# Bounding how many slot-table scatters the GpSimd queue keeps in flight during routing

A Trainium2 kernel in raw Bass, reviewed for correctness before it was run.

## The reference

~~~python
import numpy as np
import jax
import jax.numpy as jnp
def _softmax(x, axis=-1):
    return jax.nn.softmax(x, axis=axis)
def _gelu(x):
    return jax.nn.gelu(x, approximate=True)
def _silu(x):
    return jax.nn.silu(x)
def _sigmoid(x):
    return jax.nn.sigmoid(x)
def _layernorm(x, axis=-1, eps=1e-05):
    m = jnp.mean(x, axis=axis, keepdims=True)
    v = jnp.var(x, axis=axis, keepdims=True)
    return (x - m) / jnp.sqrt(v + eps)
def _scatter_add(tgt, idx, src, axis=0):
    return tgt.at[idx].add(src)
def _segment_sum(src, seg, n):
    return jax.ops.segment_sum(src, seg, n)
kernel_name = 'mk_seq_postln_d1_jaxref_r4_19c1e3'
def setup_inputs(seed: int=0):
    np.random.seed(seed)
    _w = jnp.asarray
    def _L0_attn_setup():
        import jax, jax.numpy as jnp
        import numpy as np
        B, S, H_DIM = (2, 512, 512)
        N_HEADS, D_HEAD = (16, 128)
        key = jax.random.key(seed)
        k1, k2, k3 = jax.random.split(key, 3)
        x = jax.random.normal(k1, (B, S, H_DIM), dtype=jnp.float32)
        w_qkv = jax.random.normal(k2, (H_DIM, 3 * N_HEADS * D_HEAD), dtype=jnp.float32) * 0.02
        w_o = jax.random.normal(k3, (N_HEADS * D_HEAD, H_DIM), dtype=jnp.float32) * 0.02
        return {'x': x, 'w_qkv': w_qkv, 'w_o': w_o}
    _L0_attn_in = _L0_attn_setup()
    def _L0_ffn_setup():
        import math
        import jax, jax.numpy as jnp
        import numpy as np
        from jax import lax
        D = 512
        I = 256
        E = 32
        K = 4
        NG = 8
        TKG = 3
        NSH = 2
        SCALE = 2.5
        CF = 1.25
        B, S = (2, 512)
        def _router(x, router_w, e_bias):
            scores = jax.nn.sigmoid(x @ router_w.T)
            sc = scores + e_bias[None, :]
            T = x.shape[0]
            gs = sc.reshape(T, NG, E // NG)
            group_scores = lax.top_k(gs, 2)[0].sum(-1)
            _, gidx = lax.top_k(group_scores, TKG)
            gmask = jnp.zeros((T, NG), sc.dtype).at[jnp.arange(T)[:, None], gidx].set(1.0)
            smask = jnp.repeat(gmask, E // NG, axis=1)
            masked = jnp.where(smask > 0, sc, 0.0)
            _, topk_idx = lax.top_k(masked, K)
            topk_w = jnp.take_along_axis(scores, topk_idx, axis=1)
            topk_w = topk_w / (topk_w.sum(-1, keepdims=True) + 1e-20)
            topk_w = topk_w * SCALE
            return (topk_idx.astype(jnp.int32), topk_w)
        def _moe_forward(hidden_states, router_w, e_bias, W_gate, W_up, W_down, shared_gate, shared_up, shared_down):
            b, s, d = hidden_states.shape
            T = b * s
            C = int(math.ceil(CF * T / E))
            EC = E * C
            x = hidden_states.reshape(T, d)
            topk_idx, topk_w = _router(x, router_w, e_bias)
            expert_flat = topk_idx.reshape(-1)
            w_flat = topk_w.reshape(-1)
            tok_flat = jnp.repeat(jnp.arange(T, dtype=jnp.int32), K)
            sort_ix = jnp.argsort(expert_flat)
            e_sorted = expert_flat[sort_ix]
            tok_s = tok_flat[sort_ix]
            w_s = w_flat[sort_ix]
            counts = jnp.zeros(E, jnp.int32).at[e_sorted].add(1)
            group_start = jnp.concatenate([jnp.zeros(1, jnp.int32), jnp.cumsum(counts)[:-1].astype(jnp.int32)])
            pos = jnp.arange(T * K, dtype=jnp.int32) - group_start[e_sorted]
            valid = pos < C
            dest = e_sorted * C + jnp.where(valid, pos, 0)
            slots_token = jnp.zeros(EC, jnp.int32).at[dest].add(jnp.where(valid, tok_s, 0))
            slots_w = jnp.zeros(EC, w_s.dtype).at[dest].add(jnp.where(valid, w_s, 0.0))
            Xp = x[slots_token].reshape(E, C, d)
            G = jnp.einsum('ecd,edi->eci', Xp, W_gate)
            U = jnp.einsum('ecd,edi->eci', Xp, W_up)
            Y = jnp.einsum('eci,eid->ecd', jax.nn.silu(G) * U, W_down)
            Yf = Y.reshape(EC, d) * slots_w[:, None]
            out = jnp.zeros((T, d), x.dtype).at[slots_token].add(Yf)
            shared = jax.nn.silu(x @ shared_gate.T) * (x @ shared_up.T) @ shared_down.T
            return (out + shared).reshape(b, s, d)
        key = jax.random.key(seed)
        ks = jax.random.split(key, 8)
        def rn(k, shape, scale=0.02):
            return jax.random.normal(k, shape, jnp.float32) * scale
        return {'hidden_states': jax.random.normal(ks[0], (B, S, D), jnp.float32), 'router_w': rn(ks[1], (E, D)), 'e_bias': jnp.zeros((E,), jnp.float32), 'W_gate': rn(ks[2], (E, D, I)), 'W_up': rn(ks[3], (E, D, I)), 'W_down': rn(ks[4], (E, I, D)), 'shared_gate': rn(ks[5], (I * NSH, D)), 'shared_up': rn(ks[6], (I * NSH, D)), 'shared_down': rn(ks[7], (D, I * NSH))}
    _L0_ffn_in = _L0_ffn_setup()
    _d = {'L0_attn_x': _L0_attn_in['x'], 'L0_attn_w_qkv': _L0_attn_in['w_qkv'], 'L0_attn_w_o': _L0_attn_in['w_o'], 'L0_ffn_router_w': _L0_ffn_in['router_w'], 'L0_ffn_e_bias': _L0_ffn_in['e_bias'], 'L0_ffn_W_gate': _L0_ffn_in['W_gate'], 'L0_ffn_W_up': _L0_ffn_in['W_up'], 'L0_ffn_W_down': _L0_ffn_in['W_down'], 'L0_ffn_shared_gate': _L0_ffn_in['shared_gate'], 'L0_ffn_shared_up': _L0_ffn_in['shared_up'], 'L0_ffn_shared_down': _L0_ffn_in['shared_down']}
    _x0 = _d['L0_attn_x']
    _d['L0_attn_x'] = jax.random.normal(jax.random.fold_in(jax.random.key(seed), 1), (4, 1024, 512), dtype=_x0.dtype)
    del _x0
    return _d
def reference(L0_attn_x, L0_attn_w_qkv, L0_attn_w_o, L0_ffn_router_w, L0_ffn_e_bias, L0_ffn_W_gate, L0_ffn_W_up, L0_ffn_W_down, L0_ffn_shared_gate, L0_ffn_shared_up, L0_ffn_shared_down):
    def _L0_attn_ref(x, w_qkv, w_o):
        import jax, jax.numpy as jnp
        import numpy as np
        B, S, H_DIM = (2, 512, 512)
        N_HEADS, D_HEAD = (16, 128)
        b, s, _ = x.shape
        qkv = jnp.einsum('bsh,hf->bsf', x, w_qkv)
        qkv = qkv.reshape(b, s, 3, N_HEADS, D_HEAD)
        q, k, v = (qkv[:, :, 0], qkv[:, :, 1], qkv[:, :, 2])
        q = q.transpose(0, 2, 1, 3)
        k = k.transpose(0, 2, 1, 3)
        v = v.transpose(0, 2, 1, 3)
        scores = jnp.einsum('bhqd,bhkd->bhqk', q, k) / jnp.sqrt(jnp.float32(D_HEAD))
        probs = jax.nn.softmax(scores, axis=-1)
        values = jnp.einsum('bhqk,bhkd->bhkd', probs, v)
        values = values.transpose(0, 2, 1, 3).reshape(b, s, N_HEADS * D_HEAD)
        out = jnp.einsum('bsf,fh->bsh', values, w_o)
        return out
    def _L0_ffn_ref(hidden_states, router_w, e_bias, W_gate, W_up, W_down, shared_gate, shared_up, shared_down):
        import math
        import jax, jax.numpy as jnp
        import numpy as np
        from jax import lax
        D = 512
        I = 256
        E = 32
        K = 4
        NG = 8
        TKG = 3
        NSH = 2
        SCALE = 2.5
        CF = 1.25
        B, S = (2, 512)
        def _router(x, router_w, e_bias):
            scores = jax.nn.sigmoid(x @ router_w.T)
            sc = scores + e_bias[None, :]
            T = x.shape[0]
            gs = sc.reshape(T, NG, E // NG)
            group_scores = lax.top_k(gs, 2)[0].sum(-1)
            _, gidx = lax.top_k(group_scores, TKG)
            gmask = jnp.zeros((T, NG), sc.dtype).at[jnp.arange(T)[:, None], gidx].set(1.0)
            smask = jnp.repeat(gmask, E // NG, axis=1)
            masked = jnp.where(smask > 0, sc, 0.0)
            _, topk_idx = lax.top_k(masked, K)
            topk_w = jnp.take_along_axis(scores, topk_idx, axis=1)
            topk_w = topk_w / (topk_w.sum(-1, keepdims=True) + 1e-20)
            topk_w = topk_w * SCALE
            return (topk_idx.astype(jnp.int32), topk_w)
        def _moe_forward(hidden_states, router_w, e_bias, W_gate, W_up, W_down, shared_gate, shared_up, shared_down):
            b, s, d = hidden_states.shape
            T = b * s
            C = int(math.ceil(CF * T / E))
            EC = E * C
            x = hidden_states.reshape(T, d)
            topk_idx, topk_w = _router(x, router_w, e_bias)
            expert_flat = topk_idx.reshape(-1)
            w_flat = topk_w.reshape(-1)
            tok_flat = jnp.repeat(jnp.arange(T, dtype=jnp.int32), K)
            sort_ix = jnp.argsort(expert_flat)
            e_sorted = expert_flat[sort_ix]
            tok_s = tok_flat[sort_ix]
            w_s = w_flat[sort_ix]
            counts = jnp.zeros(E, jnp.int32).at[e_sorted].add(1)
            group_start = jnp.concatenate([jnp.zeros(1, jnp.int32), jnp.cumsum(counts)[:-1].astype(jnp.int32)])
            pos = jnp.arange(T * K, dtype=jnp.int32) - group_start[e_sorted]
            valid = pos < C
            dest = e_sorted * C + jnp.where(valid, pos, 0)
            slots_token = jnp.zeros(EC, jnp.int32).at[dest].add(jnp.where(valid, tok_s, 0))
            slots_w = jnp.zeros(EC, w_s.dtype).at[dest].add(jnp.where(valid, w_s, 0.0))
            Xp = x[slots_token].reshape(E, C, d)
            G = jnp.einsum('ecd,edi->eci', Xp, W_gate)
            U = jnp.einsum('ecd,edi->eci', Xp, W_up)
            Y = jnp.einsum('eci,eid->ecd', jax.nn.silu(G) * U, W_down)
            Yf = Y.reshape(EC, d) * slots_w[:, None]
            out = jnp.zeros((T, d), x.dtype).at[slots_token].add(Yf)
            shared = jax.nn.silu(x @ shared_gate.T) * (x @ shared_up.T) @ shared_down.T
            return (out + shared).reshape(b, s, d)
        return _moe_forward(hidden_states, router_w, e_bias, W_gate, W_up, W_down, shared_gate, shared_up, shared_down)
    x = L0_attn_x
    x = _layernorm(x + _L0_attn_ref(x, L0_attn_w_qkv, L0_attn_w_o), axis=-1)
    x = _layernorm(x + _L0_ffn_ref(x, L0_ffn_router_w, L0_ffn_e_bias, L0_ffn_W_gate, L0_ffn_W_up, L0_ffn_W_down, L0_ffn_shared_gate, L0_ffn_shared_up, L0_ffn_shared_down), axis=-1)
    return x
_drawn_inputs = setup_inputs
def setup_inputs(seed=0):
    import zlib
    import numpy as np
    out = dict(_drawn_inputs(seed))
    spreads = {'L0_ffn_e_bias': (0.0, 0.327)}
    factors = {'L0_ffn_router_w': 2.972,
     'L0_ffn_W_gate': 2.773,
     'L0_ffn_W_up': 2.702,
     'L0_ffn_W_down': 2.709}
    for name, (base, spread) in spreads.items():
        noise = np.random.default_rng([zlib.crc32(name.encode()), seed]).standard_normal(out[name].shape)
        drawn = base * np.exp(spread * noise) if base else spread * noise
        out[name] = jnp.asarray(drawn.astype(out[name].dtype))
    for name, factor in factors.items():
        out[name] = (out[name] * factor).astype(out[name].dtype)
    return out
~~~

## The kernel before

This version passed the check below.

Parts that the change does not touch are left out, as marked.

~~~python
from contextlib import ExitStack
import concourse.bass as bass
from concourse import mybir
F32 = mybir.dt.float32
F32R = mybir.dt.float32r
U32 = mybir.dt.uint32
BF16 = mybir.dt.bfloat16
ALU = mybir.AluOpType
ACT = mybir.ActivationFunctionType
AX_X = mybir.AxisListType.X
P = 128
NB = 512
HI, LO = 0, 1
PASSES = ((HI, HI), (HI, LO), (LO, HI))
class Since:
    def __init__(self, eng):
        self.eng = eng
    def wait_ge(self, sem, value):
        if not (isinstance(value, int) and value <= 0):
            self.eng.wait_ge(sem, value)
def attention(nc, norm1, x, xT, w_qkv, w_o, y):
    B, S, D = x.shape
    F = w_o.shape[0]
    DH = 128
    H = F // DH
    M = B * H
    C = D // P
    T = S // P
    HALVES = S // NB
    PAIRS = M // 2
    PB = H // 2
    SCALE = float(DH) ** -0.5
    Q, K, V = range(3)
    G = 3 * HALVES
    assert T == 8 and HALVES == 2 and PB == T and C == 4
    with ExitStack() as ctx:
        def sb(name, shape, dt=F32):
            return ctx.enter_context(nc.sbuf_tensor(name, shape, dt))
        def sem(name):
            return ctx.enter_context(nc.semaphore(name))
# ... lines 41 to 60 left out
        W_AFTER = (0, T // 2 - 1, T - 3)
# ... lines 62 to 65 left out
        p_s = ctx.enter_context(nc.psum_tensor("p_s", [P, 2, S], F32))
        p_g = ctx.enter_context(nc.psum_tensor("p_g", [P, 2, NB], F32))
        p_o = ctx.enter_context(nc.psum_tensor("p_o", [P, 2, NB], F32))
# ... lines 69 to 194 left out
        @block.gpsimd
        def _(pool):
            on_pool = Since(pool)
            def lo_w(m, r):
                on_pool.wait_ge(act_w, 3 * m + r + 1)
                pool.tensor_tensor(w_sb[:, LO, r], w_raw[:, r], rounded(w_sb[:, HI, r]), ALU.subtract)\
                    .then_inc(pool_w, 1)
            def lo_wo(m, r):
                on_pool.wait_ge(act_wo, m + 1)
                pool.tensor_tensor(wo_sb[:, r, LO], wo_raw[:, r], rounded(wo_sb[:, r, HI]), ALU.subtract)\
                    .then_inc(pool_wo, 1)
            def lo_x(k):
                on_pool.wait_ge(act_x, k + 1)
                par, at = x_piece(k)
                for c in range(C):
                    ins = pool.tensor_tensor(xt_part(par, LO, c, at, P), x_raw[:, 0, c],
                                             rounded(xt_part(par, HI, c, at, P)), ALU.subtract)
                ins.then_inc(pool_x, 1)
# ... lines 213 to 227 left out
            for m in range(2):
                for r in range(3):
                    lo_w(m, r)
            pairs(pool, pair)
            lo_wo(M - 2, 0)
            lo_wo(M - 1, 1)
# ... lines 234 to 470 left out
                                        start=(r == 0 and (a, b) == PASSES[0]),
                                        stop=(r == 1 and (a, b) == PASSES[-1]))
                ins.then_inc(pe_o, 1)
            def pair(i, more_x=True):
                for s in range(2):
                    n = 2 * i + s
                    batch_par = ((i + s) >> 3) & 1
                    for t in range(T):
                        scores(n, s, t)
                        if t == 0 and not (is_last(i) and s == 1):
                            on_pe.wait_ge(pool_x, T * (((i + s) >> 3) + 1))
                        if t < G and not (is_last(i) and s == 1):
                            project(n + 1, 1 - s, t, batch_par)
                        if t == 2 and not (is_first(i) and s == 0):
                            if not is_first(i):
                                on_pe.wait_ge(dve_y, T * (i - 1) if s == 0 else T * (i - 1) + 4)
                            spread(n - 1)
                        if t >= 6 and not is_first(i):
                            if t == 6:
                                on_pe.wait_ge(dve_v, 2 * n)
                            out_tile(i, 4 * s + 2 * (t - 6))
                            out_tile(i, 4 * s + 2 * (t - 6) + 1)
            for g in range(G):
                if g < 2:
                    on_pe.wait_ge(pool_x, T // 2 * (g + 1))
                project(0, 0, g, 0)
            pe.wait_ge(dve_1, 2)
            pair(0)
            pair(1)
            with pe.Fori(2, PAIRS - 1) as i:
                pair(i)
            pair(PAIRS - 1)
            pe.wait_ge(dve_y, T * (PAIRS - 1))
            spread(M - 1)
            pe.wait_ge(dve_v, 2 * M)
            for j in range(T):
                if j in (4, 5):
                    pe.wait_ge(dve_y, T * (PAIRS - 1) + j - 1)
                out_tile(PAIRS, j)
class Chain:
    def __init__(self, eng, sem):
        self.eng, self.sem, self.n = eng, sem, 0
    def then(self, ins):
        ins.then_inc(self.sem, 1)
        self.n += 1
    def settle(self):
        self.eng.wait_ge(self.sem, self.n)
    def settle_idle(self, spare):
        self.settle()
        self.eng.memset(spare, 0.0)
    def step(self, ins):
        self.then(ins)
        self.settle()
RSQRT_SEED = 0x5F3759DF
NEWTON = 3
def ln_rsqrt(dve, link, eps, var, v, g, a):
    link.step(dve.tensor_scalar(v, var, eps, None, ALU.add))
    link.step(dve.tensor_scalar(a.bitcast(U32), v.bitcast(U32), 1, None, ALU.logical_shift_right))
    link.step(dve.tensor_scalar(g.bitcast(U32), a.bitcast(U32), -1.0, float(RSQRT_SEED), ALU.mult, ALU.add))
    for _ in range(NEWTON):
        link.step(dve.scalar_tensor_tensor(out=a, in0=g, scalar=-0.5, in1=g, op0=ALU.mult, op1=ALU.mult))
        link.step(dve.tensor_tensor(a, a, v, ALU.mult))
        link.step(dve.scalar_tensor_tensor(out=g, in0=a, scalar=1.5, in1=g, op0=ALU.add, op1=ALU.mult))
KEPT = []
class Norm1:
    EPS = 1e-5
    def __init__(self, nc, ctx, D):
        self.stack = ExitStack()
        def sb(name, shape, dt=F32):
            return self.stack.enter_context(nc.sbuf_tensor(name, shape, dt))
        def sem(name):
            return self.stack.enter_context(nc.semaphore(name))
        self.TT = TT = NB // P
        self.y = [sb("y_even", [P, TT, D])]
        self.x2 = [sb("x2_even", [P, TT, D])]
        self.bn = sb("bn", [P, TT, 6])
        self.mv = sb("mv", [P, TT, 2])
        self.small = sb("small", [P, 3, TT])
        self.spare = sb("spare", [P, 1])
        self.in_y = [sem(f"in_yb{q}") for q in range(2)]
        self.ln_c = sem("ln_c")
        self.dve_ln = sem("dve_ln")
        KEPT.append(self)
    def load(self, sp, y, c, par):
        y_v = y.rearrange("(c j p) d -> p c j d", p=P, j=self.TT)
        sp.dma_start(self.y[par][:], y_v[:, bass.ds(c, 1)].rearrange("p o j d -> p (o j) d"))\
            .then_inc(self.in_y[par], 16)
    def turn(self, dve, c):
        self.link = Chain(dve, self.ln_c)
    def read(self, dve, c, par):
        on_dve = Since(dve)
        on_dve.wait_ge(self.in_y[par], 16)
        for j in range(self.TT):
            self.link.then(dve.bn_stats(self.bn[:, j], self.y[par][:, j]))
        self.link.settle_idle(self.spare[:])
        for j in range(self.TT):
            self.link.then(dve.bn_aggr(self.mv[:, j], self.bn[:, j]))
        self.link.settle()
    def scale(self, dve):
        ln_rsqrt(dve, self.link, self.EPS, self.mv[:, :, 1], self.small[:, 0], self.small[:, 1], self.small[:, 2])
    def write(self, dve, par, tiles):
        for j in tiles:
            dve.tensor_scalar(self.x2[par][:, j], self.y[par][:, j], self.mv[:, j, 0:1], self.small[:, 1, j:j + 1],
                              ALU.subtract, ALU.mult).then_inc(self.dve_ln, 1)
class Handover:
    def __init__(self, nc, ctx, E, D, I, C_SLOTS):
        self.c_slots = C_SLOTS
def route_and_share(nc, norm1, ready, y, router_wT, e_bias, gate_T, up_T, down_T, weights, x2, acc, table, C_SLOTS):
    norm1.routing = (y, router_wT, e_bias, (gate_T, up_T, down_T), x2, table)
def experts(nc, ready, weights, x2, acc, C_SLOTS):
    KEPT[-1].experts = (weights, C_SLOTS)
def last_norm(nc, acc, out):
    norm1 = KEPT.pop()
    with norm1.stack:
        after_attention(nc, norm1, acc, out)
def after_attention(nc, norm1, acc, out):
    y, router_wT, e_bias, shared_w, x2, table = norm1.routing
    weights, C_SLOTS = norm1.experts
    N, D = y.shape
    E = router_wT.shape[1]
    I = shared_w[0].shape[1]
    IE = weights[0].shape[2]
    KC, IC, EC = D // P, I // P, IE // P
    TT = NB // P
    TURNS = N // NB
    TOPK, NG, TKG, GE, ROUTED = 4, 8, 3, E // 8, 2.5
    HALF = C_SLOTS // 2
    COLS = 2 * E
    NOBODY = 2.0 * N
    RING = 4
    GU = 2 * KC * IE
    WORDS = GU + EC * D
    assert KC == 4 and IC == 4 and EC == 2 and GE == 4 and TURNS == 8
    EARLY = (0, 2, 4, 6, 7)
    LATE = (1, 3, 5)
    PARTS_OF = {0: 0, 2: 1, 4: 0, 6: 1, 7: 0, 1: 0, 3: 1, 5: 0}
    X2_OF = {0: (0, 0), 2: (1, 0), 4: (0, 1), 6: (1, 1), 1: (2, 0), 3: (2, 1), 5: (2, 2), 7: (2, 3)}
    with ExitStack() as ctx:
        def sb(name, shape, dt=F32):
            return ctx.enter_context(nc.sbuf_tensor(name, shape, dt))
        def ps(name, shape):
            return ctx.enter_context(nc.psum_tensor(name, shape, F32))
        def sem(name):
            return ctx.enter_context(nc.semaphore(name))
        def rounded(tile):
            return tile.bitcast(F32)
        s_sb = sb("s_sb", [P, 2, 3, KC, I], F32R)
        parts = sb("x_parts", [P, 2, 2, KC, NB], F32R)
        hb = sb("hb", [P, 2, IC, NB], F32R)
        ehb = sb("ehb", [P, 2, 2, EC * C_SLOTS], F32R)
        wd_sb = parts[:, 1].rearrange("p a k t -> p (a k t)")\
            .rearrange("p (q a k d) -> p q a k d", q=2, a=2, k=EC)
        own = sb("raw_own", [P, 2, WORDS])
        arena = sb("arena", [P, 5, TT * D])
        assert 2 * WORDS == 3 * KC * I == 3 * TT * D
        s_raw = own[:].rearrange("p a w -> p (a w)").rearrange("p (r k i) -> p r k i", r=3, k=KC)
        raw_more = arena[:, 0:3].rearrange("p a w -> p (a w)").rearrange("p (q w) -> p q w", q=2)
        def as_rows(tile):
            return tile.rearrange("p (j d) -> p j d", j=TT)
        y_buf = [norm1.y[0][:], as_rows(arena[:, 0])]
        x2_buf = [norm1.x2[0][:], as_rows(arena[:, 1]), as_rows(arena[:, 4])]
        xT_plain = arena[:, 2].rearrange("p (k t) -> p k t", k=KC)
        sg = arena[:, 3, 0:2 * NB].rearrange("p (f t) -> p f t", f=2)
        hf = arena[:, 3, 2 * NB:4 * NB].rearrange("p (f t) -> p f t", f=2)
        xg = norm1.y[0][0:HALF].rearrange("p (q h) d -> p q h d", q=2)
        yo = norm1.x2[0][0:HALF].rearrange("p (q h) d -> p q h d", q=2)
        x2_late = [as_rows(own[:, q, 0:TT * D]) for q in range(2)]
        out_rows = [as_rows(arena[:, 0]), as_rows(arena[:, 1]), as_rows(arena[:, 2]), norm1.y[0][:], norm1.x2[0][:],
                    as_rows(arena[:, 4])]
        exT = sb("exT", [P, 2, KC, C_SLOTS])
        esg = sb("esg", [P, 2, EC * C_SLOTS])
        ehf = sb("ehf", [P, 2, EC * C_SLOTS])
        slots = sb("slots", [HALF, 2 * E, 2])
        who = sb("who", [HALF, 2 * E], U32)
        ident = sb("ident", [P, P])
        r_raw = sb("r_raw", [P, KC, E])
        r_sb = sb("r_sb", [P, KC, 2, E], F32R)
        before = sb("before", [P, P], BF16)
        every = sb("every", [P, P], BF16)
        iota_e = sb("iota_e", [P, E])
        iota_g = sb("iota_g", [P, NG])
        bias = sb("bias", [P, E])
        empty = sb("empty", [P, COLS * HALF // P, 2])
        bn, mv, small, spare = norm1.bn, norm1.mv, norm1.small, norm1.spare
        n_scale = sb("n_scale", [P, 2, TT])
        n_shift = sb("n_shift", [P, 2, TT])
        o_scale = sb("o_scale", [P, TURNS, TT])
        o_shift = sb("o_shift", [P, TURNS, TT])
        logit = sb("logit", [P, TT, E])
        prob = sb("prob", [P, TT, E])
        sc = sb("sc", [P, TT, E])
        pair_hi = sb("pair_hi", [P, TT * NG, 2])
        pair_lo = sb("pair_lo", [P, TT * NG, 2])
        top1 = sb("top1", [P, TT * NG])
        top2 = sb("top2", [P, TT * NG])
        top2b = sb("top2b", [P, TT * NG])
        gscore = sb("gscore", [P, TT, NG])
        g8 = sb("g8", [P, TT, 8])
        gi = sb("gi", [P, TT, 8], U32)
        g_hot = sb("g_hot", [P, TT, TKG, NG])
        g_mask = sb("g_mask", [P, TT, NG])
        masked = sb("masked", [P, TT, E])
        e8 = sb("e8", [P, TT, 8])
        ei = sb("ei", [P, TT, 8], U32)
        hot = sb("hot", [P, TT, TOPK, E])
        chosen = sb("chosen", [P, TT, E], BF16)
        tmp = sb("tmp", [P, TT, TOPK, E])
        wk = sb("wk", [P, TT, TOPK])
        wsum = sb("wsum", [P, TT])
        winv = sb("winv", [P, TT])
        taken = sb("taken", [P, E])
        pos = sb("pos", [P, TT, E])
        pos_k = sb("pos_k", [P, TT, TOPK])
        second = sb("second", [P, TT, TOPK])
        column = sb("column", [P, TT, TOPK])
        slot = sb("slot", [P, 2, TT, TOPK], U32)
        token = sb("token", [P, TT, TOPK])
        entry = sb("entry", [P, 2, TT, TOPK, 2])
        p_t = ps("p_t", [P, 2, NB])
        p_rc = ps("p_rc", [P, 2, NB])
        p_f = ps("p_f", [P, 2, 2, NB])
        p_r = p_rc[:, 0, 0:TT * 2 * E].rearrange("p (t a e) -> p t a e", t=TT, a=2)
        p_c = p_rc[:, 1]
        p_y = p_rc
        in_r, in_b, out_e = sem("in_r"), sem("in_b"), sem("out_e")
        in_s = [sem(f"in_s{f}") for f in range(IC)]
        in_d = [sem(f"in_d{h}") for h in range(2)]
        in_y = norm1.in_y
        out_x = [sem(f"out_x{q}") for q in range(3)]
        out_a = [sem(f"out_a{q}") for q in range(3)]
        out_t = [sem(f"out_t{q}") for q in range(2)]
        in_t = sem("in_t")
        act_s, dve_s, pool_s = sem("act_s"), sem("dve_s"), sem("pool_s")
        pool_c = sem("pool_c")
        ro_c, ln_c = sem("ro_c"), sem("ln_d")
        dve_st, act_ln = sem("dve_st"), sem("act_ln")
        pe_t, act_t, dve_t = sem("pe_t"), sem("act_t"), sem("dve_t")
        pe_r, dve_r, act_r = sem("pe_r"), sem("dve_r"), sem("act_r")
        dve_m, pe_c, dve_e = sem("dve_mm"), sem("pe_c"), sem("dve_e")
        pe_f, act_f, dve_f1, dve_f = sem("pe_f"), sem("act_f"), sem("dve_f1"), sem("dve_f")
        act_h, dve_h, pe_d, dve_a = sem("act_h"), sem("dve_h"), sem("pe_d"), sem("dve_a")
        in_ew = [[sem(f"in_ew{q}{r}") for r in range(3)] for q in range(RING)]
        out_ey = [sem(f"out_ey{h}") for h in range(2)]
        in_ex = [[sem(f"in_ex{q}{h}") for h in range(2)] for q in range(2)]
        dve_who = sem("dve_who")
        act_wd, dve_wd = sem("act_wd"), sem("dve_wd")
        pe_et, act_et = sem("pe_et"), sem("act_et")
        pe_ef, act_ef, dve_ef1, dve_ef = sem("pe_ef"), sem("act_ef"), sem("dve_ef1"), sem("dve_ef")
        act_eh, dve_eh, pe_ey, act_ey = sem("act_eh"), sem("dve_eh"), sem("pe_ey"), sem("act_ey")
        in_late = [sem(f"in_late{q}") for q in range(2)]
        in_o = [sem(f"in_o{q}") for q in range(len(out_rows))]
        out_o = [sem(f"out_o{q}") for q in range(len(out_rows))]
        dve_o, act_o = sem("dve_o"), sem("act_o")
        TURN_ORDER = tuple((c, False) for c in range(TURNS)) + tuple((c, True) for c in LATE)
        SHARE_ORDER = EARLY + LATE
        OUT_ORDER = (0, 2, 1, 4, 6, 3, 7, 5)
        OUT_BUF = {0: 0, 2: 1, 1: 2, 4: 3, 6: 4, 3: 5, 7: 0, 5: 1}
        OUT_USE = {c: 0 if c not in (7, 5) else 1 for c in range(TURNS)}
        def t_index(c, late):
            return TURN_ORDER.index((c, late))
        def split(c, late):
# ... lines 732 to 754 left out
        def _(sp):
# ... lines 756 to 769 left out
                if c in LATE:
                    sp.dma_start(rows_of(acc, c), x2_buf[q]).then_inc(out_a[q], 16)
            def store_a(c):
                q, k = X2_OF[c]
                on_sp.wait_ge(dve_a, TT * (share(c) + 1))
                sp.dma_start(rows_of(acc, c), x2_buf[q]).then_inc(out_a[q], 16)
            def load_expert(e):
                before = e - RING
                for r in range(2):
                    on_sp.wait_ge(pe_ef, 2 * before + r + 1)
                    sp.dma_start(gate_up_of(e)[:, r], weights[r][e].rearrange("(k p) i -> p k i", p=P))\
                        .then_inc(in_ew[e % RING][r], 16)
                on_sp.wait_ge(act_wd, before + 1)
                on_sp.wait_ge(dve_wd, before + 1)
                sp.dma_start(down_of(e), weights[2][e].rearrange("(k p) d -> p k d", p=P))\
                    .then_inc(in_ew[e % RING][2], 16)
            sp.dma_start(r_raw[:], router_wT.rearrange("(k p) e -> p k e", p=P)).then_inc(in_r, 16)
            load_shared(0)
            load_y(1)
            load_shared(1)
            load_shared(2)
            load_shared(3)
            sp.dma_start(bias[:], e_bias.partition_broadcast(P)).then_inc(in_b, 16)
            for h in range(2):
                two = slice(2 * h, 2 * h + 2)
                sp.dma_start(s_raw[:, 2, two], shared_w[2].rearrange("(k p) i -> p k i", p=P)[:, two])\
                    .then_inc(in_d[h], 16)
            load_y(2)
            store_x(0)
            sp.wait_ge(pool_c, 4)
            sp.dma_start(table.rearrange("(p n) w -> p n w", p=P), empty[:]).then_inc(out_e, 16)
            store_x(1)
            load_y(3)
            sp.wait_ge(act_s, 7)
            sp.wait_ge(dve_s, 5)
            sp.wait_ge(pool_s, 2)
            load_expert(0)
            load_expert(1)
            for u in EARLY[0:3]:
                store_x(u + 2)
                if u + 4 < TURNS:
                    load_y(u + 4)
                store_x(u + 3)
                if u + 5 < TURNS:
                    load_y(u + 5)
                store_a(u)
            store_a(6)
            sp.wait_ge(out_a[1], 32)
            sp.wait_ge(out_x[1], 32)
            sp.wait_ge(pe_r, 6)
            load_expert(2)
            load_expert(3)
            for q in range(3):
                sp.wait_ge(out_x[q], 16 * (4 if q == 2 else 2))
            for q in range(2):
                sp.wait_ge(out_t[q], 16 * TT * TOPK * (TURNS // 2))
            sp.dma_start(slots[:], table.rearrange("(p n) w -> p n w", p=HALF)).then_inc(in_t, 16)
            store_a(7)
            for e in range(RING, E):
                load_expert(e)
            def load_late(c):
                i = LATE.index(c)
                if i < 2:
                    e = E - RING + i
                    sp.wait_ge(pe_ef, 2 * e + 2)
                    sp.wait_ge(act_wd, e + 1)
                    sp.wait_ge(dve_wd, e + 1)
                else:
                    sp.wait_ge(pe_t, TT * (t_index(LATE[0], True) + 1))
                sp.dma_start(x2_late[i % 2], rows_of(x2, c)).then_inc(in_late[i % 2], 16)
            def load_o(c):
                q = OUT_BUF[c]
                on_sp.wait_ge(out_o[q], 16 * OUT_USE[c])
                sp.dma_start(out_rows[q], rows_of(acc, c)).then_inc(in_o[q], 16)
            def store_o(c, tiles=range(TT)):
                q = OUT_BUF[c]
                i = OUT_ORDER.index(c)
                on_sp.wait_ge(act_o, TT * i + tiles[-1] + 1)
                at = slice(tiles[0], tiles[-1] + 1)
                sp.dma_start(rows_of(out_v, c)[:, at], out_rows[q][:, at]).then_inc(out_o[q], 16)
            load_late(1)
            load_late(3)
            for h in range(2):
                sp.wait_ge(out_ey[h], 16 * E)
            sp.wait_ge(pe_ef, 2 * E)
            sp.wait_ge(act_wd, E)
            sp.wait_ge(dve_wd, E)
            load_o(0)
            load_late(5)
            for c in (2, 1, 4, 6, 3):
                load_o(c)
            store_o(0)
            store_o(2)
            load_o(7)
            load_o(5)
            for c in (1, 4, 6, 3, 7):
                store_o(c)
            store_o(5, range(0, 2))
            store_o(5, range(2, 4))
            for q in range(len(out_rows)):
                sp.wait_ge(out_o[q], {0: 32, 1: 48}.get(q, 16))
        @block.gpsimd
        def _(pool):
            on_pool = Since(pool)
            pool.memset(ident[:], 0.0).then_inc(pool_c, 1)
            pool.wait_ge(pool_c, 1)
            pool.affine_select(out=ident[:], in_=ident[:], compare_op=ALU.not_equal, fill=1.0, base=0,
                               pattern=[[-1, P]], channel_multiplier=1).then_inc(pool_c, 1)
            pool.memset(every[:], 1.0).then_inc(pool_c, 1)
            pool.memset(empty[:], NOBODY).then_inc(pool_c, 1)
            pool.wait_ge(pool_c, 3)
            pool.affine_select(out=before[:], in_=every[:], compare_op=ALU.is_gt, fill=0.0, base=0,
                               pattern=[[1, P]], channel_multiplier=-1).then_inc(pool_c, 1)
            pool.iota(iota_e[:], [[1, E]], base=0, channel_multiplier=0,
                      allow_small_or_imprecise_dtypes=True).then_inc(pool_c, 1)
            pool.iota(iota_g[:], [[1, NG]], base=0, channel_multiplier=0,
                      allow_small_or_imprecise_dtypes=True).then_inc(pool_c, 1)
            pool.iota(token[:], [[P, TT], [0, TOPK]], base=-NB, channel_multiplier=1,
                      allow_small_or_imprecise_dtypes=True).then_inc(pool_c, 1)
            pool.memset(taken[:], 0.0).then_inc(pool_c, 1)
            for h in range(2):
                two = slice(2 * h, 2 * h + 2)
                pool.wait_ge(act_s, 6 + h)
                pool.tensor_tensor(s_sb[:, LO, 2, two], s_raw[:, 2, two], rounded(s_sb[:, HI, 2, two]),
                                   ALU.subtract).then_inc(pool_s, 1)
            pool.wait_ge(out_e, 16)
            for c in range(TURNS):
                on_pool.wait_ge(dve_e, c + 1)
                for j in range(TT):
                    for k in range(TOPK):
                        pool.indirect_dma_start(
                            table, bass.IndirectOffsetOnAxis(slot[:, c % 2, j, k:k + 1], 0),
                            entry[:, c % 2, j, k], None,
                            bounds_check=C_SLOTS * E - 1, oob_is_err=False).then_inc(out_t[c % 2], 16)
            def gather(e):
                on_pool.wait_ge(pe_et, 2 * (e - 1))
                for h in range(2):
                    pool.indirect_dma_start(xg[:, e % 2, h], None, x2,
                                            bass.IndirectOffsetOnAxis(who[:, 2 * e + h:2 * e + h + 1], 0),
                                            bounds_check=N - 1, oob_is_err=False).then_inc(in_ex[e % 2][h], 16)
            def add(e):
                for h in range(2):
                    on_pool.wait_ge(act_ey, 2 * e + h + 1)
                    for g in range(2):
                        on_pool.wait_ge(out_ey[g], 16 * e)
                    pool.indirect_dma_start(acc, bass.IndirectOffsetOnAxis(who[:, 2 * e + h:2 * e + h + 1], 0),
                                            yo[:, e % 2, h], None, bounds_check=N - 1, oob_is_err=False,
                                            compute_op=ALU.add).then_inc(out_ey[h], 16)
            pool.wait_ge(act_ln, TT * 6)
            pool.wait_ge(dve_who, 1)
            for e in range(4):
                gather(e)
            for q in range(3):
                pool.wait_ge(out_a[q], 16 * (4 if q == 2 else 2))
            for e in range(E):
                if e + 4 < E:
                    gather(e + 4)
                add(e)
        @block.scalar
        def _(act):
            on_act = Since(act)
            def hi_shared(f):
                act.wait_ge(in_s[f], 32)
                act.copy(s_sb[:, HI, 0:2, :, cols(f)], s_raw[:, 0:2, :, cols(f)]).then_inc(act_s, 1)
            def hi_shared_down(h):
                two = slice(2 * h, 2 * h + 2)
                act.wait_ge(in_d[h], 16)
                act.copy(s_sb[:, HI, 2, two], s_raw[:, 2, two]).then_inc(act_s, 1)
            def write_x(c):
                q, k = X2_OF[c]
                on_act.wait_ge(dve_st, c)
                on_act.wait_ge(out_x[q], 16 * k)
                on_act.wait_ge(out_a[q], 16 * k)
                if q == 2:
                    on_act.wait_ge(pe_t, TT * (c - 1))
                for j in range(TT):
                    act.activation(x2_buf[q][:, j], y_buf[c % 2][:, j], ACT.Identity,
                                   bias=n_shift[:, c % 2, j:j + 1], scale=n_scale[:, c % 2, j:j + 1])\
                        .then_inc(act_ln, 1)
            def hi_t(c, j, late=False):
                t = t_index(c, late)
                on_act.wait_ge(pe_t, TT * t + j + 1)
                if split(c, late):
                    n = share(c)
                    if j == 0 and c == 3:
                        on_act.wait_ge(pe_ey, 2 * E)
                    elif j == 0:
                        on_act.wait_ge(pe_f, IC * {7: 3, 1: 5}.get(c, n - 1))
                    to = parts[:, PARTS_OF[c], HI, :, cols(j)]
                else:
                    if j == 0:
                        on_act.wait_ge(pe_r, c - 1)
                    to = xT_plain[:, :, cols(j)]
                act.copy(to, tile_t(j)).then_inc(act_t, 1)
            def sigmoid_r(c):
                on_act.wait_ge(dve_m, c)
                if split(c, False):
                    on_act.wait_ge(dve_r, share(c) + 1)
                    act.activation(prob[:], logit[:], ACT.Sigmoid).then_inc(act_r, 1)
                else:
                    on_act.wait_ge(pe_r, c + 1)
                    act.activation(prob[:], p_r[:, :, 0], ACT.Sigmoid).then_inc(act_r, 1)
            def hidden(n, f):
                on_act.wait_ge(pe_f, IC * n + f + 1)
                on_act.wait_ge(dve_f1, IC * n + f - 1)
                act.activation(sg[:, f % 2], p_f[:, f % 2, 0], ACT.Sigmoid).then_inc(act_f, 1)
                on_act.wait_ge(dve_f, IC * n + f + 1)
                if f == 0:
                    on_act.wait_ge(pe_d, TT * n)
                act.copy(hb[:, HI, f], hf[:, f % 2]).then_inc(act_h, 1)
            def hi_down(e):
                on_act.wait_ge(in_ew[e % RING][2], 16 * (e // RING + 1))
                on_act.wait_ge(pe_ey, 2 * (e - 1))
                act.copy(wd_sb[:, e % 2, HI], down_of(e)).then_inc(act_wd, 1)
            def copy_x(e):
                for b in range(2):
                    on_act.wait_ge(pe_et, 2 * e + b + 1)
                    if b == 0:
                        on_act.wait_ge(pe_ef, 2 * (e - 1))
                    act.copy(exT[:, e % 2, 2 * b:2 * b + 2], transposed(b)).then_inc(act_et, 1)
            def sigmoid_e(e):
                on_act.wait_ge(pe_ef, 2 * e + 1)
                on_act.wait_ge(dve_ef1, e - 1)
                act.activation(esg[:, e % 2], expert_hidden(e, 0), ACT.Sigmoid).then_inc(act_ef, 1)
            def hi_h(e):
                on_act.wait_ge(dve_ef, e + 1)
                on_act.wait_ge(pe_ey, 2 * (e - 1))
                act.copy(ehb[:, e % 2, HI], ehf[:, e % 2]).then_inc(act_eh, 1)
            def weigh_e(e, h):
                on_act.wait_ge(pe_ey, 2 * e + h + 1)
                on_act.wait_ge(out_ey[h], 16 * (e - 1))
                act.activation(yo[:, e % 2, h], p_y[0:HALF, h], ACT.Copy,
                               scale=slots[:, 2 * e + h, 1:2]).then_inc(act_ey, 1)
            def write_o(c, tiles=range(TT)):
                q = OUT_BUF[c]
                on_act.wait_ge(dve_o, OUT_ORDER.index(c) + 1 + (c == 5 and tiles[0] == 2))
                for j in tiles:
                    act.activation(out_rows[q][:, j], out_rows[q][:, j], ACT.Identity,
                                   bias=o_shift[:, c, j:j + 1], scale=o_scale[:, c, j:j + 1]).then_inc(act_o, 1)
            act.wait_ge(in_r, 16)
            act.copy(r_sb[:, :, HI], r_raw[:]).then_inc(act_s, 1)
            for j in range(TT):
                hi_t(0, j)
            hi_shared(0)
            hi_shared(1)
            sigmoid_r(0)
            hi_shared(2)
            write_x(1)
            hi_shared(3)
            hi_shared_down(0)
            hi_shared_down(1)
            for n, u in enumerate(EARLY[0:3]):
                hidden(n, 0)
                hi_t(u + 1, 0)
                hi_t(u + 1, 1)
                hidden(n, 1)
                hi_t(u + 1, 2)
                hi_t(u + 1, 3)
                write_x(u + 2)
                hidden(n, 2)
                sigmoid_r(u + 1)
# ... lines 1031 to 1102 left out
        def _(dve):
# ... lines 1104 to 1173 left out
            def weigh(c):
                par = c % 2
                on_dve.wait_ge(pe_c, c)
                on_dve.wait_ge(out_t[par], 16 * TT * TOPK * (c // 2))
                ro.step(tt(hot[:], ei[:, :, 0:TOPK].unsqueeze(3).to_broadcast([P, TT, TOPK, E]),
                           iota_e[:].unsqueeze(1).unsqueeze(1).to_broadcast([P, TT, TOPK, E]), ALU.is_equal))
                ro.then(dve.tensor_reduce(chosen[:], hot[:].rearrange("p t k e -> p t e k"), AX_X, ALU.max))
                ro.step(tt(tmp[:], hot[:], prob[:].unsqueeze(2).to_broadcast([P, TT, TOPK, E]), ALU.mult))
                ro.step(dve.tensor_reduce(wk[:], tmp[:], AX_X, ALU.add))
                dve.nop().then_inc(dve_m, 1)
                ro.step(dve.tensor_reduce(wsum[:], wk[:], AX_X, ALU.add))
                ro.step(ts(winv[:], wsum[:], 1e-20, None, ALU.add))
                ro.step(dve.reciprocal(wsum[:], winv[:]))
                ro.step(tt(wk[:], wk[:], wsum[:].unsqueeze(2).to_broadcast([P, TT, TOPK]), ALU.mult))
                ro.then(ts(entry[:, par, :, :, 1], wk[:], ROUTED, None, ALU.mult))
                ro.step(ts(token[:], token[:], float(NB), None, ALU.add))
                ro.then(dve.tensor_copy(entry[:, par, :, :, 0], token[:]))
            def place(c):
# ... lines 1192 to 1195 left out
                ro.then(tt(taken[:], taken[:], counts[:, TT], ALU.add))
                ro.step(tt(tmp[:], hot[:], pos[:].unsqueeze(2).to_broadcast([P, TT, TOPK, E]), ALU.mult))
                ro.step(dve.tensor_reduce(pos_k[:], tmp[:], AX_X, ALU.add))
                ro.then(ts(second[:], pos_k[:], float(HALF), None, ALU.is_ge))
                ro.step(ts(column[:], ei[:, :, 0:TOPK], 2.0, None, ALU.mult))
                ro.step(stt(out=column[:], in0=second[:], scalar=float(1 - HALF * COLS), in1=column[:],
                            op0=ALU.mult, op1=ALU.add))
# ... lines 1203 to 1574 left out
N_EXPERTS_FACTOR = (5, 4)
def build(nc, x, xT, w_qkv, w_o, router_wT, e_bias, w_gate, w_up, w_down, gate_T, up_T, down_T, out):
    B, S, D = x.shape
    N, E = B * S, w_gate.shape[0]
    a, b = N_EXPERTS_FACTOR
    c_slots = -(-a * N // (b * E))
    def scratch(name, shape):
        return nc.dram_tensor(name, shape, F32, kind="Internal").ap()
# ... lines 1583 to 1592 left out
def kernel(**inputs):
# ... lines 1594 to 1615 left out
    for name, a in laid_out.items():
        a = _np.ascontiguousarray(a)
        arrays[f"in_{name}"] = a
        args.append(nc.dram_tensor(f"in_{name}", a.shape, _mybir.dt.from_np(a.dtype), kind="ExternalInput").ap())
    args.append(nc.dram_tensor("out_rows", x.shape, F32, kind="ExternalOutput").ap())
# ... lines 1621 to 1624 left out
~~~

## The change

The routing phase scatters one (token, weight) entry per partition into the slot table with sixteen indirect DMAs per turn, all issued back to back from GpSimd. The change adds `AT_ONCE = 2` and makes the queue wait, before each scatter after the first two of a turn, until enough earlier scatters of the same parity have finished. This limits the scatters of one turn in flight to two, while the destinations, entries and completion counts stay as they were.

~~~diff
--- before.py
+++ after.py
@@ -597,8 +597,9 @@
     HALF = C_SLOTS // 2
     COLS = 2 * E
     NOBODY = 2.0 * N
     RING = 4
+    AT_ONCE = 2
     GU = 2 * KC * IE
     WORDS = GU + EC * D
     assert KC == 4 and IC == 4 and EC == 2 and GE == 4 and TURNS == 8
     EARLY = (0, 2, 4, 6, 7)
@@ -896,8 +897,11 @@
             for c in range(TURNS):
                 on_pool.wait_ge(dve_e, c + 1)
                 for j in range(TT):
                     for k in range(TOPK):
+                        done = TT * TOPK * (c // 2) + TOPK * j + k + 1 - AT_ONCE
+                        if TOPK * j + k >= AT_ONCE:
+                            pool.wait_ge(out_t[c % 2], 16 * done)
                         pool.indirect_dma_start(
                             table, bass.IndirectOffsetOnAxis(slot[:, c % 2, j, k:k + 1], 0),
                             entry[:, c % 2, j, k], None,
                             bounds_check=C_SLOTS * E - 1, oob_is_err=False).then_inc(out_t[c % 2], 16)
~~~

## The check

The check is the build for the chip, then a run in the instruction-level simulator with its race detector on. The run must end, and the outputs must be finite and agree with the reference within bounds. The ways it can end:

A. it passes
B. a data race: two accesses to the same memory (SBUF, PSUM or DRAM) that nothing orders, a PSUM bank conflict among them
C. a semaphore race: a wait that different increments can meet, or an increment or clear that is not ordered with a wait and can change what the wait sees
D. deadlock or hang: instructions wait on each other for ever, whether the build finds the cycle, the simulator stops, or the run times out
E. NaN or inf turns up in an output or on the way
F. wrong values: finite, but they differ from the reference by more than the check allows
G. a read of memory that was never written or still holds another tile's data, or an access out of bounds
H. the build refuses the kernel: no space, an operand or instruction that the hardware rules do not allow, or a check of the builder such as low-precision accumulation
I. the chip stops the program with an error

## The review, before the run

**What changes.** Only the GpSimd scatter loop changes. Let i = `TOPK * j + k`, from 0 to 15, and base = 16·(c//2). Scatters 0 and 1 go out at once. From i = 2 the queue first waits for `out_t[c % 2] >= 16 * done`, with done = base + i − 1.

**Counts and deadlock: safe.** Before scatter i, base + i scatters have been issued on that semaphore and the wait asks for base + i − 1.
- For c = 0, i = 2 the wait is 16 with two issued. For c = 6, i = 15 it is 16·62 = 992 with 63 issued.
- The wait never asks for an increment from a DMA not yet issued. The DMAs depend on nothing later in the GpSimd stream.
- The total per parity stays 64 DMAs, or 1024. That still matches the SP wait `16 * TT * TOPK * (TURNS // 2)`.

**Turn boundaries: safe.** `weigh(c)` on VectorE waits for `out_t[par]` at `16 * TT * TOPK * (c // 2)`, and GpSimd waits for `dve_e` at c + 1. All earlier scatters of the same parity are therefore complete before turn c adds any. That wait is exact because nothing else on the semaphore is outstanding.

**Data: safe.** `entry` and `slot` are double-buffered by parity. They are rewritten only after the full count. `table` is initialised under `out_e`, and `slots` is read only after both full counts. No new wait guards a buffer, and the indices, bounds and numerics are unchanged.

**Other engines: safe.** GpSimd merely reaches its gathers later. They already wait for `dve_who`, which lies behind the same scatters. No other engine's progress is needed by the new waits.

**Least trusted: the meaning of the intermediate wait.** Take c = 0, i = 3. Scatters 0, 1 and 2 have been issued, and the wait is `out_t[0] >= 32`.
- The preceding wait, at 16, was passed with scatters 0 and 1 both outstanding. The count of 16 could be all of scatter 0, all of scatter 1, or some engines of each.
- Now 32 can be reached by 0+1, 0+2, 1+2, or a mixture of partial completions. The same ambiguity recurs at all 14 waits of each of the 8 turns, 112 in all.

The Trainium skill's "DMA: Bandwidth & Descriptors" page says that sixteen engines each post their own +1, and that one queue does not order the completion of its DMAs. It names this case, two in-flight DMAs on one semaphore with a wait for a multiple of 16, and calls for one semaphore per in-flight slot. GpSimd issue order does not repair this, because issue is not completion.

The rest of the visible code avoids the pattern. `in_ex` has a semaphore per parity and half. `add` waits for both `out_ey` semaphores at 16·e before issuing the next accumulate. `in_s[f]` carries two loads but is waited on only at the full 32. Before this change `out_t` was waited on only at full-turn totals, when every issued increment was needed.

With `AT_ONCE = 1` each wait would equal everything issued and be exact. With two, it needs two semaphores alternating by scatter. As written, values should come out right, but a detector that checks which increments meet a wait has grounds to stop at the first such wait. The remaining doubt is whether the simulator treats completions on one GpSimd queue as ordered. If it does, the kernel passes.

Chances: A 27%, B 3%, C 65%, D 2%, E 0.5%, F 1%, G 0.5%, H 0.5%, I 0.5%.

Forecast: C

## The result

The version failed with a semaphore race.

~~~text
SemaphoreRace: Pool (I-5213) waits for semaphore $172 out_t0 >= 16, which can be met by Pool (I-5207) (incremented it to 16) and also by Pool (I-5210) (incremented it to 32): on hardware the wait may pass after either.
~~~

## The repair

A later version passed the same check. Against the failing version:

~~~diff
--- before.py
+++ after.py
@@ -592,19 +592,18 @@
     IE = weights[0].shape[2]
     KC, IC, EC = D // P, I // P, IE // P
     TT = NB // P
     TURNS = N // NB
     TOPK, NG, TKG, GE, ROUTED = 4, 8, 3, E // 8, 2.5
     HALF = C_SLOTS // 2
     COLS = 2 * E
     NOBODY = 2.0 * N
     RING = 4
-    AT_ONCE = 2
     GU = 2 * KC * IE
     WORDS = GU + EC * D
     assert KC == 4 and IC == 4 and EC == 2 and GE == 4 and TURNS == 8
     EARLY = (0, 2, 4, 6, 7)
     LATE = (1, 3, 5)
     PARTS_OF = {0: 0, 2: 1, 4: 0, 6: 1, 7: 0, 1: 0, 3: 1, 5: 0}
     X2_OF = {0: (0, 0), 2: (1, 0), 4: (0, 1), 6: (1, 1), 1: (2, 0), 3: (2, 1), 5: (2, 2), 7: (2, 3)}
     with ExitStack() as ctx:
         def sb(name, shape, dt=F32):
@@ -817,19 +816,19 @@
             store_a(6)
             sp.wait_ge(out_a[1], 32)
             sp.wait_ge(out_x[1], 32)
             sp.wait_ge(pe_r, 6)
             load_expert(2)
             load_expert(3)
             for q in range(3):
                 sp.wait_ge(out_x[q], 16 * (4 if q == 2 else 2))
             for q in range(2):
-                sp.wait_ge(out_t[q], 16 * TT * TOPK * (TURNS // 2))
+                sp.wait_ge(out_t[q], 16 * TT * TOPK // 2 * TURNS)
             sp.dma_start(slots[:], table.rearrange("(p n) w -> p n w", p=HALF)).then_inc(in_t, 16)
             store_a(7)
             for e in range(RING, E):
                 load_expert(e)
             def load_late(c):
                 i = LATE.index(c)
                 if i < 2:
                     e = E - RING + i
                     sp.wait_ge(pe_ef, 2 * e + 2)
@@ -892,25 +891,23 @@
                 two = slice(2 * h, 2 * h + 2)
                 pool.wait_ge(act_s, 6 + h)
                 pool.tensor_tensor(s_sb[:, LO, 2, two], s_raw[:, 2, two], rounded(s_sb[:, HI, 2, two]),
                                    ALU.subtract).then_inc(pool_s, 1)
             pool.wait_ge(out_e, 16)
             for c in range(TURNS):
                 on_pool.wait_ge(dve_e, c + 1)
                 for j in range(TT):
                     for k in range(TOPK):
-                        done = TT * TOPK * (c // 2) + TOPK * j + k + 1 - AT_ONCE
-                        if TOPK * j + k >= AT_ONCE:
-                            pool.wait_ge(out_t[c % 2], 16 * done)
+                        on_pool.wait_ge(out_t[k % 2], 16 * ((TT * TOPK * c + TOPK * j + k) // 2))
                         pool.indirect_dma_start(
                             table, bass.IndirectOffsetOnAxis(slot[:, c % 2, j, k:k + 1], 0),
                             entry[:, c % 2, j, k], None,
-                            bounds_check=C_SLOTS * E - 1, oob_is_err=False).then_inc(out_t[c % 2], 16)
+                            bounds_check=C_SLOTS * E - 1, oob_is_err=False).then_inc(out_t[k % 2], 16)
             def gather(e):
                 on_pool.wait_ge(pe_et, 2 * (e - 1))
                 for h in range(2):
                     pool.indirect_dma_start(xg[:, e % 2, h], None, x2,
                                             bass.IndirectOffsetOnAxis(who[:, 2 * e + h:2 * e + h + 1], 0),
                                             bounds_check=N - 1, oob_is_err=False).then_inc(in_ex[e % 2][h], 16)
             def add(e):
                 for h in range(2):
                     on_pool.wait_ge(act_ey, 2 * e + h + 1)
@@ -1172,19 +1169,20 @@
                 for j in range(TT):
                     ro.then(dve.max(e8[:, j], masked[:, j]))
                 ro.settle_idle(spare[:])
                 for j in range(TT):
                     ro.then(dve.max_index(ei[:, j], e8[:, j], masked[:, j]))
                 ro.settle()
             def weigh(c):
                 par = c % 2
                 on_dve.wait_ge(pe_c, c)
-                on_dve.wait_ge(out_t[par], 16 * TT * TOPK * (c // 2))
+                for q in range(2):
+                    on_dve.wait_ge(out_t[q], 16 * TT * TOPK // 2 * (c - 1))
                 ro.step(tt(hot[:], ei[:, :, 0:TOPK].unsqueeze(3).to_broadcast([P, TT, TOPK, E]),
                            iota_e[:].unsqueeze(1).unsqueeze(1).to_broadcast([P, TT, TOPK, E]), ALU.is_equal))
                 ro.then(dve.tensor_reduce(chosen[:], hot[:].rearrange("p t k e -> p t e k"), AX_X, ALU.max))
                 ro.step(tt(tmp[:], hot[:], prob[:].unsqueeze(2).to_broadcast([P, TT, TOPK, E]), ALU.mult))
                 ro.step(dve.tensor_reduce(wk[:], tmp[:], AX_X, ALU.add))
                 dve.nop().then_inc(dve_m, 1)
                 ro.step(dve.tensor_reduce(wsum[:], wk[:], AX_X, ALU.add))
                 ro.step(ts(winv[:], wsum[:], 1e-20, None, ALU.add))
                 ro.step(dve.reciprocal(wsum[:], winv[:]))
~~~

## Which parts matter

Each of these was run through the same check:

- the repair without its part at lines 601 to 601 (from `AT_ONCE = 2`) of the failing version: passed the check
- the repair without its part at lines 826 to 826 (from `sp.wait_ge(out_t[q], 16 * TT * TOPK * (TURNS // 2))`) of the failing version: passed the check
- the repair without its part at lines 1181 to 1181 (from `on_dve.wait_ge(out_t[par], 16 * TT * TOPK * (c // 2))`) of the failing version: passed the check
- only the part of the repair at lines 907 to 907 (from `bounds_check=C_SLOTS * E - 1, oob_is_err=False).then_inc(out_t[c % 2],`) of the failing version: deadlocked ("DeadlockException: Deadlock detected! / simulate(): machine quiescent with 9 timeline(s) still parked — deadlock: /   core 0 I-4904: parked on SemWait { wait: SyncWait { sync_type: semaphore, id: 182, ant_name: Some("act_ln"), wait_mode: sem_ge_imm, wait_value: Some(16), wait_reg: None }, receive_overhead_ns: 0 }")
- only the part of the repair at lines 826 to 826 (from `sp.wait_ge(out_t[q], 16 * TT * TOPK * (TURNS // 2))`) of the failing version: failed with a semaphore race, as before
- only the part of the repair at lines 901 to 903 (from `done = TT * TOPK * (c // 2) + TOPK * j + k + 1 - AT_ONCE`) of the failing version: failed with a semaphore race, as before

## Why

**Where the message comes from.** Number the scatters of turn c by i = `TOPK * j + k`, from 0 to 15. The failing version put this in front of scatter i, from i = 2 on:

`done = TT * TOPK * (c // 2) + TOPK * j + k + 1 - AT_ONCE`
`pool.wait_ge(out_t[c % 2], 16 * done)`

Every scatter of the turn increments the same `out_t[c % 2]`. The value 16 on `out_t0` is asked for only at c = 0, i = 2, where done = 0 + 2 + 1 − 2 = 1. At c = 2 the first such wait is already 16·17 = 272.

In Pool's order, scatters 0 and 1 go out unwaited, and then comes this wait. They are the only increments of `out_t0` so far, so they are the two that the tool counts as reaching 16 and 32. Either can finish first, and either alone raises the semaphore to 16. That is the message: met by I-5207 "and also by" I-5210.

The wait was meant to say that scatter 0 is done. It says only that sixteen increments out of thirty-two have arrived. Each later throttling wait likewise asks for one scatter fewer than the number issued. The tool stopped at the first.

**What cures it.** Two parts are needed together: the new wait at 901–903 and the increment at 907, moved to `out_t[k % 2]`. Let n = 16c + 4j + k; then k % 2 equals n % 2. Exactly n // 2 earlier scatters used that semaphore, and the wait asks for 16·(n // 2). That is everything issued on it, so no other increment can stand in. At most one scatter per semaphore is in flight, two in all. This cures the ambiguity and keeps the intended depth.

Neither part works alone:
- Only 901–903: scatters 0 and 1 still both increment `out_t[0]`, and n = 2 still waits there for 16. The run failed with a semaphore race as before.
- Only 907: at c = 0, i = 4 the old wait asks `out_t[0]` for 48. Ahead of it in Pool's stream stand scatters 0 to 3, of which only 0 and 2 feed `out_t[0]`, giving 32. The next feeder is scatter 4, behind the wait. That run deadlocked; the parked `act_ln` wait it printed is one of nine.

**What does not matter to the check.**
- Deleting `AT_ONCE`: the repair passed without it.
- Line 826: 16·16·4 and 16·16 // 2·8 are both 1024. The repair passed without it, and alone it left the race.
- Line 1181: the repair passed with the old wait kept.

By count the old wait at 1181 fits the new semaphores less well. For even c it asks for 256·(c // 2), which includes turn c − 1, so VectorE waits longer than it must. For odd c it looks only at `out_t[1]` and does not itself name the last even-k scatter of turn c − 2, whose `entry` half is about to be rewritten. The call before it, `weigh(c - 1)` on the same engine, has already waited for `out_t[0]` at 128·(c − 1), which includes that scatter; `token` grows by `NB` per call, so the calls run in turn order. So the reuse is still covered, through that earlier call. The new form asks both semaphores for 128·(c − 1), exactly turns 0 to c − 2.

**Not settled.** The two needed parts without any of the other three were not run.

## On a chip

On a chip the wait can pass early, because the Trainium skill's page "DMA: Bandwidth & Descriptors" says a DMA's sixteen engines post their increments independently and that two in-flight DMAs on one semaphore can fill each other's count. In the code shown these waits guard no buffer, and reuse of `entry` and the read of `table` rest on full totals, so the likely harm is only that the limit of two scatters in flight does not hold. No chip run is shown.

## The review in hindsight

The review named both the cause and the letter. The deciding step was to list what is outstanding at a wait instead of stopping at the deadlock count: "The count of 16 could be all of scatter 0, all of scatter 1, or some engines of each." That is the tool's message almost exactly, at the wait the tool picked.

It also drew the right contrast with the version before, where `out_t` was waited on only at totals that needed every issued increment. It proposed the form the repair took, two semaphores alternating by scatter.

The doubt it kept open was whether the simulator treats completions on one GpSimd queue as ordered; the run answered that it does not for this wait. No real flaw shows. Its worked example used i = 3 and the value 32, while the first failing wait is i = 2 with 16, a case it covered in passing.

## What to carry to other kernels

When a change adds a wait in the middle of a stream of DMAs, compare the value waited for with everything already issued on that semaphore. If it is less than the total, another DMA still in flight may be able to supply the increments, even when all were issued from one queue in order. To keep N in flight, rotate N semaphores and have each wait ask for everything issued on its own. Move waits and increments together: here changing only the increments deadlocked, and changing only the waits left the race.
